# Start-up of the tensor engine: warm-up matmuls placed around the first two field gathers, and the weight wait moved ahead of them

A Trainium2 kernel in raw Bass, reviewed for correctness before it was run.

## The reference

~~~python
import numpy as np
import jax
import jax.numpy as jnp
def _softmax(x, axis=-1):
    return jax.nn.softmax(x, axis=axis)
def _gelu(x):
    return jax.nn.gelu(x, approximate=True)
def _silu(x):
    return jax.nn.silu(x)
def _sigmoid(x):
    return jax.nn.sigmoid(x)
def _layernorm(x, axis=-1, eps=1e-05):
    m = jnp.mean(x, axis=axis, keepdims=True)
    v = jnp.var(x, axis=axis, keepdims=True)
    return (x - m) / jnp.sqrt(v + eps)
def _scatter_add(tgt, idx, src, axis=0):
    return tgt.at[idx].add(src)
def _segment_sum(src, seg, n):
    return jax.ops.segment_sum(src, seg, n)
kernel_name = 'mk_dlrm_tower_d1_rec_r8_2c91ea'
def setup_inputs(seed: int=0):
    np.random.seed(seed)
    _w = jnp.asarray
    def _rec_inputs():
        import jax
        import jax.numpy as jnp
        _tk = jax.random.key(seed)
        dense_ctx = jax.random.normal(jax.random.fold_in(_tk, 190), (1024, 16), jnp.float32)
        ids = jnp.stack([jax.random.randint(jax.random.fold_in(_tk, 200 + f), (1024,), 0, v, jnp.int32) for f, v in enumerate([1250, 125000, 1000, 125000, 1000, 12500, 1250, 1000, 1000, 125000, 1000, 1000, 1250, 125000, 1000, 12500, 125000, 1000, 1250, 125000, 12500, 1000, 1250, 12500, 12500, 125000, 1000, 1000, 1000, 1250, 12500, 12500])], axis=1)
        tbl_0 = 0.05 * jax.random.normal(jax.random.fold_in(_tk, 500 + 0), (1250, 16), jnp.float32)
        tbl_1 = 0.05 * jax.random.normal(jax.random.fold_in(_tk, 500 + 1), (125000, 16), jnp.float32)
        tbl_2 = 0.05 * jax.random.normal(jax.random.fold_in(_tk, 500 + 2), (1000, 16), jnp.float32)
        tbl_3 = 0.05 * jax.random.normal(jax.random.fold_in(_tk, 500 + 3), (125000, 16), jnp.float32)
        tbl_4 = 0.05 * jax.random.normal(jax.random.fold_in(_tk, 500 + 4), (1000, 16), jnp.float32)
        tbl_5 = 0.05 * jax.random.normal(jax.random.fold_in(_tk, 500 + 5), (12500, 16), jnp.float32)
        tbl_6 = 0.05 * jax.random.normal(jax.random.fold_in(_tk, 500 + 6), (1250, 16), jnp.float32)
        tbl_7 = 0.05 * jax.random.normal(jax.random.fold_in(_tk, 500 + 7), (1000, 16), jnp.float32)
        tbl_8 = 0.05 * jax.random.normal(jax.random.fold_in(_tk, 500 + 8), (1000, 16), jnp.float32)
        tbl_9 = 0.05 * jax.random.normal(jax.random.fold_in(_tk, 500 + 9), (125000, 16), jnp.float32)
        tbl_10 = 0.05 * jax.random.normal(jax.random.fold_in(_tk, 500 + 10), (1000, 16), jnp.float32)
        tbl_11 = 0.05 * jax.random.normal(jax.random.fold_in(_tk, 500 + 11), (1000, 16), jnp.float32)
        tbl_12 = 0.05 * jax.random.normal(jax.random.fold_in(_tk, 500 + 12), (1250, 16), jnp.float32)
        tbl_13 = 0.05 * jax.random.normal(jax.random.fold_in(_tk, 500 + 13), (125000, 16), jnp.float32)
        tbl_14 = 0.05 * jax.random.normal(jax.random.fold_in(_tk, 500 + 14), (1000, 16), jnp.float32)
        tbl_15 = 0.05 * jax.random.normal(jax.random.fold_in(_tk, 500 + 15), (12500, 16), jnp.float32)
        tbl_16 = 0.05 * jax.random.normal(jax.random.fold_in(_tk, 500 + 16), (125000, 16), jnp.float32)
        tbl_17 = 0.05 * jax.random.normal(jax.random.fold_in(_tk, 500 + 17), (1000, 16), jnp.float32)
        tbl_18 = 0.05 * jax.random.normal(jax.random.fold_in(_tk, 500 + 18), (1250, 16), jnp.float32)
        tbl_19 = 0.05 * jax.random.normal(jax.random.fold_in(_tk, 500 + 19), (125000, 16), jnp.float32)
        tbl_20 = 0.05 * jax.random.normal(jax.random.fold_in(_tk, 500 + 20), (12500, 16), jnp.float32)
        tbl_21 = 0.05 * jax.random.normal(jax.random.fold_in(_tk, 500 + 21), (1000, 16), jnp.float32)
        tbl_22 = 0.05 * jax.random.normal(jax.random.fold_in(_tk, 500 + 22), (1250, 16), jnp.float32)
        tbl_23 = 0.05 * jax.random.normal(jax.random.fold_in(_tk, 500 + 23), (12500, 16), jnp.float32)
        tbl_24 = 0.05 * jax.random.normal(jax.random.fold_in(_tk, 500 + 24), (12500, 16), jnp.float32)
        tbl_25 = 0.05 * jax.random.normal(jax.random.fold_in(_tk, 500 + 25), (125000, 16), jnp.float32)
        tbl_26 = 0.05 * jax.random.normal(jax.random.fold_in(_tk, 500 + 26), (1000, 16), jnp.float32)
        tbl_27 = 0.05 * jax.random.normal(jax.random.fold_in(_tk, 500 + 27), (1000, 16), jnp.float32)
        tbl_28 = 0.05 * jax.random.normal(jax.random.fold_in(_tk, 500 + 28), (1000, 16), jnp.float32)
        tbl_29 = 0.05 * jax.random.normal(jax.random.fold_in(_tk, 500 + 29), (1250, 16), jnp.float32)
        tbl_30 = 0.05 * jax.random.normal(jax.random.fold_in(_tk, 500 + 30), (12500, 16), jnp.float32)
        tbl_31 = 0.05 * jax.random.normal(jax.random.fold_in(_tk, 500 + 31), (12500, 16), jnp.float32)
        _rk = jax.random.fold_in(_tk, 7)
        W_top1 = 0.0693375 * jax.random.normal(jax.random.fold_in(_tk, 801), (208, 512), jnp.float32)
        W_top2 = 0.0441942 * jax.random.normal(jax.random.fold_in(_tk, 802), (512, 256), jnp.float32)
        W_top3 = 0.0625 * jax.random.normal(jax.random.fold_in(_tk, 803), (256, 1), jnp.float32)
        b_top1 = jnp.zeros((512,), jnp.float32)
        b_top2 = jnp.zeros((256,), jnp.float32)
        return (dense_ctx, ids, tbl_0, tbl_1, tbl_2, tbl_3, tbl_4, tbl_5, tbl_6, tbl_7, tbl_8, tbl_9, tbl_10, tbl_11, tbl_12, tbl_13, tbl_14, tbl_15, tbl_16, tbl_17, tbl_18, tbl_19, tbl_20, tbl_21, tbl_22, tbl_23, tbl_24, tbl_25, tbl_26, tbl_27, tbl_28, tbl_29, tbl_30, tbl_31, W_top1, b_top1, W_top2, b_top2, W_top3)
    dense_ctx, ids, tbl_0, tbl_1, tbl_2, tbl_3, tbl_4, tbl_5, tbl_6, tbl_7, tbl_8, tbl_9, tbl_10, tbl_11, tbl_12, tbl_13, tbl_14, tbl_15, tbl_16, tbl_17, tbl_18, tbl_19, tbl_20, tbl_21, tbl_22, tbl_23, tbl_24, tbl_25, tbl_26, tbl_27, tbl_28, tbl_29, tbl_30, tbl_31, W_top1, b_top1, W_top2, b_top2, W_top3 = _rec_inputs()
    def _L0_rec_setup():
        import jax, jax.numpy as jnp
        import numpy as np
        B, M, D = (2048, 32, 16)
        LAYERS = [64, 64, 64]
        key = jax.random.key(seed)
        ks = jax.random.split(key, 4)
        inp = {'embeddings': jax.random.normal(ks[0], (B, M, D), dtype=jnp.float32)}
        hk_1 = M
        for i, hk in enumerate(LAYERS):
            scale = (2.0 / (M * hk_1 + hk)) ** 0.5
            inp[f'W{i}'] = jax.random.normal(ks[i + 1], (M, hk_1, hk), dtype=jnp.float32) * scale
            hk_1 = hk
        return inp
    _L0_rec_all = _L0_rec_setup()
    _L0_rec_in = {k: v for k, v in _L0_rec_all.items() if k in ('W0', 'W1', 'W2')}
    del _L0_rec_all
    return {'dense_ctx': dense_ctx, 'ids': ids, 'tbl_0': tbl_0, 'tbl_1': tbl_1, 'tbl_2': tbl_2, 'tbl_3': tbl_3, 'tbl_4': tbl_4, 'tbl_5': tbl_5, 'tbl_6': tbl_6, 'tbl_7': tbl_7, 'tbl_8': tbl_8, 'tbl_9': tbl_9, 'tbl_10': tbl_10, 'tbl_11': tbl_11, 'tbl_12': tbl_12, 'tbl_13': tbl_13, 'tbl_14': tbl_14, 'tbl_15': tbl_15, 'tbl_16': tbl_16, 'tbl_17': tbl_17, 'tbl_18': tbl_18, 'tbl_19': tbl_19, 'tbl_20': tbl_20, 'tbl_21': tbl_21, 'tbl_22': tbl_22, 'tbl_23': tbl_23, 'tbl_24': tbl_24, 'tbl_25': tbl_25, 'tbl_26': tbl_26, 'tbl_27': tbl_27, 'tbl_28': tbl_28, 'tbl_29': tbl_29, 'tbl_30': tbl_30, 'tbl_31': tbl_31, 'W_top1': W_top1, 'b_top1': b_top1, 'W_top2': W_top2, 'b_top2': b_top2, 'W_top3': W_top3, 'L0_rec_W0': _L0_rec_in['W0'], 'L0_rec_W1': _L0_rec_in['W1'], 'L0_rec_W2': _L0_rec_in['W2']}
def reference(dense_ctx, ids, tbl_0, tbl_1, tbl_2, tbl_3, tbl_4, tbl_5, tbl_6, tbl_7, tbl_8, tbl_9, tbl_10, tbl_11, tbl_12, tbl_13, tbl_14, tbl_15, tbl_16, tbl_17, tbl_18, tbl_19, tbl_20, tbl_21, tbl_22, tbl_23, tbl_24, tbl_25, tbl_26, tbl_27, tbl_28, tbl_29, tbl_30, tbl_31, W_top1, b_top1, W_top2, b_top2, W_top3, L0_rec_W0, L0_rec_W1, L0_rec_W2):
    import jax
    import jax.numpy as jnp
    def _L0_rec_ref(embeddings, W0, W1, W2):
        import jax, jax.numpy as jnp
        import numpy as np
        B, M, D = (2048, 32, 16)
        LAYERS = [64, 64, 64]
        x0 = embeddings
        xk = x0
        outs = []
        for W in (W0, W1, W2):
            xk = jax.nn.relu(jnp.einsum('bmd,bhd,mhk->bkd', x0, xk, W))
            outs.append(jnp.sum(xk, axis=2))
        return jnp.concatenate(outs, axis=1)
    e = jnp.stack([tbl_0[ids[:, 0]], tbl_1[ids[:, 1]], tbl_2[ids[:, 2]], tbl_3[ids[:, 3]], tbl_4[ids[:, 4]], tbl_5[ids[:, 5]], tbl_6[ids[:, 6]], tbl_7[ids[:, 7]], tbl_8[ids[:, 8]], tbl_9[ids[:, 9]], tbl_10[ids[:, 10]], tbl_11[ids[:, 11]], tbl_12[ids[:, 12]], tbl_13[ids[:, 13]], tbl_14[ids[:, 14]], tbl_15[ids[:, 15]], tbl_16[ids[:, 16]], tbl_17[ids[:, 17]], tbl_18[ids[:, 18]], tbl_19[ids[:, 19]], tbl_20[ids[:, 20]], tbl_21[ids[:, 21]], tbl_22[ids[:, 22]], tbl_23[ids[:, 23]], tbl_24[ids[:, 24]], tbl_25[ids[:, 25]], tbl_26[ids[:, 26]], tbl_27[ids[:, 27]], tbl_28[ids[:, 28]], tbl_29[ids[:, 29]], tbl_30[ids[:, 30]], tbl_31[ids[:, 31]]], axis=1)
    z = _L0_rec_ref(e, L0_rec_W0, L0_rec_W1, L0_rec_W2)
    z = z.reshape(z.shape[0], -1)
    h = jnp.concatenate([z, dense_ctx], axis=1)
    h = jnp.maximum(h @ W_top1 + b_top1, 0.0)
    h = jnp.maximum(h @ W_top2 + b_top2, 0.0)
    y = h @ W_top3
    return y
_drawn_inputs = setup_inputs
def setup_inputs(seed=0):
    import zlib
    import numpy as np
    out = dict(_drawn_inputs(seed))
    spreads = {'b_top1': (0.0, 2.0), 'b_top2': (0.0, 0.8)}
    factors = {'tbl_0': 8.0,
     'tbl_1': 8.0,
     'tbl_2': 8.0,
     'tbl_3': 8.0,
     'tbl_4': 8.0,
     'tbl_5': 8.0,
     'tbl_6': 8.0,
     'tbl_7': 8.0,
     'tbl_8': 8.0,
     'tbl_9': 8.0,
     'tbl_10': 8.0,
     'tbl_11': 8.0,
     'tbl_12': 8.0,
     'tbl_13': 8.0,
     'tbl_14': 8.0,
     'tbl_15': 8.0,
     'tbl_16': 8.0,
     'tbl_17': 8.0,
     'tbl_18': 8.0,
     'tbl_19': 8.0,
     'tbl_20': 8.0,
     'tbl_21': 8.0,
     'tbl_22': 8.0,
     'tbl_23': 8.0,
     'tbl_24': 8.0,
     'tbl_25': 8.0,
     'tbl_26': 8.0,
     'tbl_27': 8.0,
     'tbl_28': 8.0,
     'tbl_29': 8.0,
     'tbl_30': 8.0,
     'tbl_31': 8.0,
     'L0_rec_W0': 3.688,
     'L0_rec_W1': 8.0,
     'L0_rec_W2': 8.0,
     'dense_ctx': 7.483}
    for name, (base, spread) in spreads.items():
        noise = np.random.default_rng([zlib.crc32(name.encode()), seed]).standard_normal(out[name].shape)
        drawn = base * np.exp(spread * noise) if base else spread * noise
        out[name] = jnp.asarray(drawn.astype(out[name].dtype))
    for name, factor in factors.items():
        out[name] = (out[name] * factor).astype(out[name].dtype)
    return out
~~~

## The kernel before

This version passed the check below.

~~~python
import concourse.bass as bass
from concourse import mybir
from contextlib import ExitStack
COPIES = "CCCCDABDABDABDABCDABCDABCDABCD"
LIST_PARTS = ((0, 16, 0, 5, 3, 4), (0, 16, 1, 16, 4, 4), (0, 16, 0, 18, 4, 3), (0, 8, 1, 0, 1, 4), (8, 8, 1, 4, 3, 4))
LAYER0_TILES = (0, 1, 2, 3, 4)
MATES = 104
def field_of(copy):
    return 8 * "ABCD".index(COPIES[copy // 8]) + copy % 8
def cin_tower_kernel(nc, dense_t, ids, table, first_row, w_top1, b_top1, w_top2, b_top2, w_top3,
                     w0_in, w0_swapped_in, w1_in, w2_in, y_out):
    fp32, i32 = mybir.dt.float32, mybir.dt.int32
    ALU, ACT = mybir.AluOpType, mybir.ActivationFunctionType
    P = 128
    _, PERIODS, GATHERS = ids.shape
    FIELDS = len(first_row)
    EMB = table.shape[1]
    HID = w1_in.shape[2]
    CTX, BATCH = dense_t.shape
    TOP1, TOP2 = w_top1.shape[1], w_top2.shape[1]
    BT = BATCH // PERIODS
    HALF = 512
    N = 2 * HALF
    DH = EMB // 2
    QUAD = P // FIELDS
    EMBS = 2
    TILES = FIELDS // QUAD
    STEPS = 2 * TILES
    UNITS = TILES // 2
    L0 = len(LAYER0_TILES)
    RING0 = 3
    GROUPS = [(0, 4), (4, 4)]
    BUFFERS = 3
    LISTS = 3
    RING = 5
    YV = 96
    LENGTH = 8 * len(COPIES)
    LAST = PERIODS - 1
    def order(p):
        if p == 0:
            return [(1, 0, 0), (1, 0, 1), (2, 0, 0), (2, 0, 1)]
        if p == LAST:
            return [(2, p, 0), (2, p, 1)]
        first = [(1, 1, 0)] if p == 1 else []
        if p == LAST - 1:
            return [(1, p, 1), (1, LAST, 0), (2, p, 0), (1, LAST, 1), (2, p, 1)]
        return first + [(1, p, 1), (1, p + 1, 0), (2, p, 0), (2, p, 1)]
    ORDER = [seg for p in range(PERIODS) for seg in order(p)]
    def pair_no(layer, p, half, u):
        return ORDER.index((layer, p, half)) * UNITS + u
    FIELDS_AT = {(0, 0): 1, (0, 7): 2, (0, 13): 3}
    SUM0 = {(0, 7): [(k, 1) for k in range(L0)]}
    for p in range(1, PERIODS - 2):
        extra = UNITS if p == 1 else 0
        if p + 3 < PERIODS:
            FIELDS_AT[p, extra + 8] = p + 3
    for p in range(PERIODS - 2):
        for k in range(L0):
            at = (1, k + 2) if p == 0 else (p, (UNITS if p == 1 else 0) + 9 + k)
            SUM0.setdefault(at, []).append((k, p + 2))
    TOWER = [(0, 4), (4, 4), (8, 4), (12, 2), (14, 1), (15, 1)]
    TOWER_AT = {(5, 5): (0, 0), (6, 5): (0, 1), (7, 5): (0, 2), (8, 5): (0, 3),
                (9, 5): (1, 0), (10, 5): (1, 1), (11, 5): (1, 2), (12, 5): (1, 3),
                (13, 5): (2, 0), (13, 14): (2, 1), (14, 1): (2, 2), (14, 5): (2, 3),
                (14, 10): (3, 0), (14, 14): (3, 1), (14, 18): (3, 2),
                (15, 5): (4, 0), (15, 6): (4, 1), (15, 7): (4, 2)}
    def top1_stages(g):
        return 2 if TOWER[g][1] == 4 else 1
    def stages(g):
        return top1_stages(g) + 2
    def stages_before(g):
        return sum(stages(a) for a in range(g))
    def on_vector(q, k):
        return q < 2 or k == 0
    def made_before(q, k, vector):
        return sum(on_vector(a, b) == vector for a in range(q + 1) for b in range(L0) if (a, b) < (q, k))
    def slot(q, t):
        return q % BUFFERS * TILES + t
    def wait_for(eng, sem, value):
        if value > 0:
            eng.wait_ge(sem, value)
    with ExitStack() as ctx:
        def sb(name, shape, dt=fp32):
            return ctx.enter_context(nc.sbuf_tensor(name, shape, dt))
        def ps(name, shape):
            return ctx.enter_context(nc.psum_tensor(name, shape, fp32))
        def sem(name):
            return ctx.enter_context(nc.semaphore(name))
        w0 = sb("w0", [P, L0, HID])
        w1 = sb("w1", [P, STEPS, HID])
        w2 = sb("w2", [P, STEPS, HID])
        t1a = sb("t1a", [P, TOP1])
        t1b = sb("t1b", [HID + CTX, TOP1])
        t2 = sb("t2", [P, TOP1 // P, TOP2])
        t3 = sb("t3", [P, TOP2 // P])
        b1 = sb("b1", [P, TOP1 // P])
        b2 = sb("b2", [P, TOP2 // P])
        ident = sb("ident", [P, P])
        idx = sb("idx", [P, PERIODS, GATHERS], i32)
        emb = [sb(f"emb{n}", [P, GATHERS * EMB]) for n in range(EMBS)]
        rows = sb("rows", [P, BUFFERS * TILES, N])
        mates = sb("mates", [P, N])
        prod0 = sb("prod0", [P, RING0, N])
        prod = sb("prod", [P, RING, 2, N])
        base = prod0[:, 0, 0:GATHERS].bitcast(i32)
        x1 = [sb(f"x1{n}", [P, N]) for n in "ab"]
        zin12 = [sb(f"zin12{n}", [P, N]) for n in range(2)]
        zin3_field = sb("zin3_field", [HID + FIELDS, N])
        zin3, field = zin3_field[0:HID, :], zin3_field[HID:HID + FIELDS, :]
        za = sb("za", [P, BATCH])
        zb_yv = sb("zb_yv", [P, BATCH])
        zb, yv = zb_yv[0:HID + CTX, :], zb_yv[YV:YV + 1, :]
        h1 = sb("h1", [P, TOP1 // P, 4 * BT])
        h2 = sb("h2", [P, TOP2 // P, 4 * BT])
        w0_swapped = h1[:, :, :].rearrange("p m b -> p (m b)")[:, 0:L0 * HID].rearrange("p (t k) -> p t k", k=HID)
        x2 = [ps(f"x2{n}", [P, N]) for n in "ab"]
        acc = [ps(f"acc{n}", [P, HALF]) for n in "ab"]
        acc0 = ps("acc0", [P, HALF])
        spread = ps("spread", [P, HALF])
        tower = spread
        field_dram = nc.dram_tensor("field_dram", [LISTS, LENGTH, N], fp32, kind="Internal").ap()
        s_w0, s_w0sum, s_w12 = sem("s_w0"), sem("s_w0sum"), sem("s_w12")
        s_top, s_ctx = sem("s_top"), sem("s_ctx")
        s_idx, s_base, s_at = sem("s_idx"), sem("s_base"), sem("s_at")
        s_ident0, s_ident = sem("s_ident0"), sem("s_ident")
        s_gather = [sem(f"s_gather{n}") for n in range(EMBS)]
        s_turned, s_field, s_listed = sem("s_turned"), sem("s_field"), sem("s_listed")
        s_mates = sem("s_mates")
        s_rows = [sem(f"s_rows{g}") for g in range(len(GROUPS))]
        s_first = [sem(f"s_first{t}") for t in range(UNITS)]
        s_prod0v, s_prod0p = sem("s_prod0v"), sem("s_prod0p")
        s_prod, s_used = sem("s_prod"), sem("s_used")
        s_l0 = sem("s_l0")
        s_x1 = [sem(f"s_x1{n}") for n in "ab"]
        s_x2 = [sem(f"s_x2{n}") for n in "ab"]
        s_z1, s_z2, s_z3 = sem("s_z1"), sem("s_z2"), sem("s_z3")
        s_za, s_zb = sem("s_za"), sem("s_zb")
        s_tower, s_act, s_y = sem("s_tower"), sem("s_act"), sem("s_y")
        def tower_cols(g):
            first, count = TOWER[g]
            return slice(first * BT, (first + count) * BT)
        def acc_of(layer, p):
            return acc0 if (layer, p) == (2, LAST) else acc[p % 2]
        block = ctx.enter_context(nc.Block())
        @block.sync
        def _(sp):
            def list_fields(q):
                sp.wait_ge(s_field, q + 1)
                if q >= LISTS:
                    sp.wait_ge(s_prod, pair_no(1, q - LISTS, 0, UNITS - 1) + 1)
                for j, count, half, first, step, times in LIST_PARTS:
                    to = bass.AP(field_dram.tensor, (q % LISTS * LENGTH + first * 8) * N,
                                 [[HALF, 2 * count], [step * 8 * N, times], [1, HALF]])
                    part = bass.AP(zin3_field[:, :].tensor, (HID + 2 * j) * N + half * HALF,
                                   [[N, 2 * count], [0, times], [1, HALF]])
                    sp.dma_start(to, part).then_inc(s_listed, 16)
                sp.wait_ge(s_listed, (q + 1) * len(LIST_PARTS) * 16)
            def mates_in(q):
                wait_for(sp, s_prod0v, made_before(q, 0, True))
                wait_for(sp, s_prod0p, made_before(q, 0, False))
                part = bass.AP(field_dram.tensor, (q % LISTS * LENGTH + MATES) * N, [[N, P], [1, N]])
                sp.dma_start(mates[:, :], part).then_inc(s_mates, 16)
            def spread_rows(q, t, count, done):
                part = bass.AP(field_dram.tensor, (q % LISTS * LENGTH + t) * N, [[N, P], [1, count * N]])
                to = slot(q, t)
                sp.dma_start(rows[:, to:to + count, :], part).then_inc(done, 16)
            def rows_in(q, g):
                t, count = GROUPS[g]
                if q >= BUFFERS:
                    sp.wait_ge(s_prod, pair_no(2, q - BUFFERS, 1, (t + count) // 2 - 1) + 1)
                wait_for(sp, s_rows[g], (q - 1) * 16)
                spread_rows(q, t, count, s_rows[g])
            sp.dma_start(idx[:, :, :], ids).then_inc(s_idx, 16)
            sp.dma_start(w0[:, :, :], w0_in).then_inc(s_w0, 16)
            sp.dma_start(w0_swapped, w0_swapped_in).then_inc(s_w0, 16)
            for w, w_in in ((w1, w1_in), (w2, w2_in)):
                sp.dma_start(w[:, :, :], w_in).then_inc(s_w12, 16)
            sp.dma_start(t1a[:, :], w_top1[0:P, :]).then_inc(s_top, 16)
            sp.dma_start(t1b[:, :], w_top1[P:, :]).then_inc(s_top, 16)
            sp.dma_start(t2[:, :, :], w_top2.rearrange("(t p) n -> p t n", p=P)).then_inc(s_top, 16)
            sp.dma_start(t3[:, :], w_top3.rearrange("(t p) o -> p (t o)", p=P),
                         allow_slow_non_contiguous=True).then_inc(s_top, 16)
            sp.dma_start(b1[:, :], b_top1.rearrange("(t p) -> p t", p=P),
                         allow_slow_non_contiguous=True).then_inc(s_top, 16)
            sp.dma_start(b2[:, :], b_top2.rearrange("(t p) -> p t", p=P),
                         allow_slow_non_contiguous=True).then_inc(s_top, 16)
            sp.dma_start(zb[HID:HID + CTX, :], dense_t).then_inc(s_ctx, 16)
            list_fields(0)
            mates_in(0)
            for h in range(UNITS):
                spread_rows(0, 2 * h, 2, s_first[h])
            for q in range(1, PERIODS):
                list_fields(q)
                mates_in(q)
                for g in range(len(GROUPS)):
                    rows_in(q, g)
            for g in range(len(TOWER)):
                sp.wait_ge(s_act, stages_before(g + 1))
                sp.dma_start(y_out[tower_cols(g), :].rearrange("b o -> o b"), yv[:, tower_cols(g)]).then_inc(s_y, 16)
            sp.wait_ge(s_y, len(TOWER) * 16)
        @block.gpsimd
        def _(pool):
            nc.gpsimd.memset(ident[:, :], 0.0).then_inc(s_ident0, 1)
            pool.wait_ge(s_ident0, 1)
            nc.gpsimd.affine_select(out=ident[:, :], in_=ident[:, :], compare_op=ALU.not_equal, fill=1.0,
                                    base=0, pattern=[[-1, P]], channel_multiplier=1).then_inc(s_ident, 1)
            def gather(q):
                wait_for(pool, s_turned, q - EMBS + 1)
                for j in range(GATHERS):
                    pool.indirect_dma_start(
                        out=emb[q % EMBS][:, j * EMB:(j + 1) * EMB], out_offset=None, in_=table,
                        in_offset=bass.IndirectOffsetOnAxis(ap=idx[:, q, j:j + 1], axis=0)
                    ).then_inc(s_gather[q % EMBS], 16)
            def product0(q, k):
                t = LAYER0_TILES[k]
                if k == 1:
                    pool.drain()
                    pool.wait_ge(s_mates, (q + 1) * 16)
                    pool.wait_ge(s_rows[0], q * 16)
                if t == GROUPS[1][0]:
                    pool.wait_ge(s_rows[1], q * 16)
                wait_for(pool, s_l0, q * L0 + k - RING0 + 1)
                nc.gpsimd.tensor_tensor(prod0[:, (q * L0 + k) % RING0, :], rows[:, slot(q, t), :], mates[:, :],
                                        ALU.mult).then_inc(s_prod0p, 1)
            pool.wait_ge(s_at, 1)
            for q in range(3):
                gather(q)
            for q in range(2, PERIODS):
                if q + 1 < PERIODS:
                    gather(q + 1)
                for k in range(1, L0):
                    product0(q, k)
        @block.vector
        def _(dve):
            for f, row in enumerate(first_row):
                part = slice(f // GATHERS * BT, (f // GATHERS + 1) * BT)
                last = nc.vector.memset(base[part, f % GATHERS:f % GATHERS + 1], row)
            last.then_inc(s_base, 1)
            dve.wait_ge(s_base, 1)
            dve.wait_ge(s_idx, 16)
            base_row = base.rearrange("q (o j) -> q o j", o=1).to_broadcast([P, PERIODS, GATHERS])
            nc.vector.tensor_tensor(idx[:, :, :], idx[:, :, :], base_row, ALU.add).then_inc(s_at, 1)
            dve.wait_ge(s_w0, 32)
            nc.vector.tensor_tensor(w0[:, :, :], w0[:, :, :], w0_swapped, ALU.add).then_inc(s_w0sum, 1)
            def rows_wait(q, t):
                if q == 0:
                    if t % 2 == 0:
                        dve.wait_ge(s_first[t // 2], 16)
                else:
                    for g, (start, _) in enumerate(GROUPS):
                        if t == start:
                            dve.wait_ge(s_rows[g], q * 16)
            def product0(q, k):
                t = LAYER0_TILES[k]
                if k == 0:
                    dve.wait_ge(s_mates, (q + 1) * 16)
                rows_wait(q, t)
                wait_for(dve, s_l0, q * L0 + k - RING0 + 1)
                nc.vector.tensor_tensor(prod0[:, (q * L0 + k) % RING0, :], rows[:, slot(q, t), :], mates[:, :],
                                        ALU.mult).then_inc(s_prod0v, 1)
            def outer(layer, p, half, u):
                n = pair_no(layer, p, half, u)
                t = 2 * u
                if layer == 1 and half == 0:
                    rows_wait(p, t)
                if u == 0:
                    dve.wait_ge((s_x1 if layer == 1 else s_x2)[half], p + 1)
                wait_for(dve, s_used, n - RING + 1)
                at = slot(p, t)
                x = (x1 if layer == 1 else x2)[half]
                xs = x[:, :].rearrange("q (o n) -> q o n", o=1).to_broadcast([P, 2, N])
                nc.vector.tensor_tensor(prod[:, n % RING, :, :], rows[:, at:at + 2, :], xs, ALU.mult).then_inc(s_prod, 1)
            def sum_d(to, z, done):
                nc.vector.tensor_reduce(to, z[:, :].rearrange("k (b d) -> k b d", d=EMB),
                                        mybir.AxisListType.X, ALU.add).then_inc(done, 1)
            def sum12(p):
                dve.wait_ge(s_z1, p + 1)
                dve.wait_ge(s_z2, p + 1)
                sum_d(za[:, p * BT:(p + 1) * BT], zin12[p % 2], s_za)
            def sum3(p):
                dve.wait_ge(s_z3, p + 1)
                sum_d(zb[0:HID, p * BT:(p + 1) * BT], zin3, s_zb)
            for k in range(L0):
                product0(0, k)
            for p in range(PERIODS):
                for layer, q, half in order(p):
                    if (layer, half) == (2, 0) and 0 < p < LAST:
                        sum3(p - 1)
                        if p + 2 < PERIODS:
                            product0(p + 2, 0)
                    for u in range(UNITS):
                        outer(layer, q, half, u)
                    if (layer, q, half) == (1, 0, 1):
                        for k in range(L0):
                            product0(1, k)
                    if (layer, q, half) == (2, 0, 1):
                        product0(2, 0)
                    if (layer, half) == (2, 0):
                        if p == LAST:
                            sum3(p - 1)
                        sum12(p)
            sum3(LAST)
        @block.tensor
        def _(pe):
            def turn_fields(q, towers):
                wait_for(pe, s_field, q)
                wait_for(pe, s_act, towers)
                pe.wait_ge(s_gather[q % EMBS], (q // EMBS + 1) * GATHERS * 16)
                by_d = emb[q % EMBS][:, :].rearrange("b (n d) -> b d n", d=DH)
                for d in range(DH):
                    part = slice(d % QUAD * FIELDS, (d % QUAD + 1) * FIELDS)
                    mm = nc.tensor.matmul(spread[part, d // QUAD * P:(d // QUAD + 1) * P], by_d[:, d, :], ident[:, :],
                                          start=True, stop=True)
                mm.then_inc(s_turned, 1)
            def contract(to, w, operand, first, last):
                for c in range(2):
                    mm = nc.tensor.matmul(to[c * HID:(c + 1) * HID, :], w, operand[:, c * HALF:(c + 1) * HALF],
                                          start=first, stop=last)
                return mm
            def layer0(k, q):
                if on_vector(q, k):
                    pe.wait_ge(s_prod0v, made_before(q, k, True) + 1)
                else:
                    pe.wait_ge(s_prod0p, made_before(q, k, False) + 1)
                if k == 0:
                    wait_for(pe, s_x1[1], q)
                contract(acc0, w0[:, k, :], prod0[:, (q * L0 + k) % RING0, :], k == 0, k == L0 - 1).then_inc(s_l0, 1)
            def outer(layer, p, half, u):
                n = pair_no(layer, p, half, u)
                pe.wait_ge(s_prod, n + 1)
                if (half, u) == (0, 0):
                    if (layer, p) == (2, LAST):
                        pe.wait_ge(s_x1[1], PERIODS)
                    elif layer == 1:
                        wait_for(pe, s_z3, p - 1)
                    else:
                        pe.wait_ge(s_z2, p + 1)
                for i in range(2):
                    step = half * TILES + 2 * u + i
                    mm = contract(acc_of(layer, p), (w1 if layer == 1 else w2)[:, step, :], prod[:, n % RING, i, :],
                                  step == 0, step == STEPS - 1)
                mm.then_inc(s_used, 1)
            def tower_step(g, stage, fields):
                first, count = TOWER[g]
                width = count * BT
                cols = tower_cols(g)
                parts = TOP1 // P // top1_stages(g)
                wait_for(pe, s_act, stages_before(g) + stage)
                pe.wait_ge(s_field, fields)
                if stage == 0:
                    pe.wait_ge(s_za, first + count)
                    pe.wait_ge(s_zb, first + count)
                if stage < top1_stages(g):
                    for j in range(parts):
                        m = slice((parts * stage + j) * P, (parts * stage + j + 1) * P)
                        to = tower[:, j * width:(j + 1) * width]
                        nc.tensor.matmul(to, t1a[:, m], za[:, cols], start=True, stop=False)
                        mm = nc.tensor.matmul(to, t1b[:, m], zb[:, cols], start=False, stop=True)
                elif stage == top1_stages(g):
                    for j in range(TOP2 // P):
                        for k in range(TOP1 // P):
                            mm = nc.tensor.matmul(tower[:, j * width:(j + 1) * width], t2[:, k, j * P:(j + 1) * P],
                                                  h1[:, k, 0:width], start=(k == 0), stop=(k == TOP1 // P - 1))
                else:
                    for k in range(TOP2 // P):
                        mm = nc.tensor.matmul(tower[0:1, 0:width], t3[:, k:k + 1], h2[:, k, 0:width],
                                              start=(k == 0), stop=(k == TOP2 // P - 1))
                mm.then_inc(s_tower, 1)
            pe.wait_ge(s_ident, 1)
            turn_fields(0, 0)
            pe.wait_ge(s_w0sum, 1)
            for k in range(L0):
                layer0(k, 0)
            pe.wait_ge(s_w12, 32)
            pe.wait_ge(s_top, 6 * 16)
            pe.wait_ge(s_ctx, 16)
            towers, turned = 0, 1
            for p in range(PERIODS):
                for i in range(len(order(p)) * UNITS):
                    layer, q, half = order(p)[i // UNITS]
                    outer(layer, q, half, i % UNITS)
                    if (p, i) in FIELDS_AT:
                        turn_fields(FIELDS_AT[p, i], towers)
                        turned += 1
                    for k, q in SUM0.get((p, i), []):
                        layer0(k, q)
                    if (p, i) in TOWER_AT:
                        g, stage = TOWER_AT[p, i]
                        tower_step(g, stage, turned)
                        towers += 1
            for stage in range(stages(len(TOWER) - 1)):
                tower_step(len(TOWER) - 1, stage, turned)
        @block.scalar
        def _(act):
            def fields_out(q):
                act.wait_ge(s_turned, q + 1)
                wait_for(act, s_listed, q * len(LIST_PARTS) * 16)
                by_d = field[:, :].rearrange("n (f g d b) -> n d g f b", f=2, g=DH // QUAD, b=BT)
                turned = spread[:, 0:2 * P].rearrange("q (g f b) -> q g f b", f=2, b=BT)
                for d in range(QUAD):
                    last = nc.scalar.activation(by_d[:, d, :, :, :], turned[d * FIELDS:(d + 1) * FIELDS, :, :, :], ACT.Copy)
                last.then_inc(s_field, 1)
            def relu_twice(to, src, done):
                for h in range(2):
                    for c in range(2):
                        last = nc.scalar.activation(to[h * HID:(h + 1) * HID, c * HALF:(c + 1) * HALF],
                                                    src[c * HID:(c + 1) * HID, :], ACT.Relu)
                last.then_inc(done, 1)
            def relu_changed_over(to, src, done):
                for block in range(P // FIELDS):
                    for c in range(2):
                        of = c * HID + (block + 1) % 2 * FIELDS
                        last = nc.scalar.activation(to[block * FIELDS:(block + 1) * FIELDS, c * HALF:(c + 1) * HALF],
                                                    src[of:of + FIELDS, :], ACT.Relu)
                last.then_inc(done, 1)
            def relu_once(to, src, done):
                by_d = to.rearrange("k (b d) -> k d b", d=EMB)
                for c in range(2):
                    half = src[c * HID:(c + 1) * HID, :].rearrange("k (d b) -> k d b", b=BT)
                    last = nc.scalar.activation(by_d[:, c * DH:(c + 1) * DH, :], half, ACT.Relu)
                last.then_inc(done, 1)
            def relu1(q):
                act.wait_ge(s_l0, (q + 1) * L0)
                if q >= 1:
                    act.wait_ge(s_prod, pair_no(1, q - 1, 0, UNITS - 1) + 1)
                relu_twice(x1[0], acc0, s_x1[0])
                if q >= 2:
                    act.wait_ge(s_za, q - 1)
                relu_once(zin12[q % 2][0:HID, :], acc0, s_z1)
            def relu1_changed_over(q):
                if q >= 1:
                    act.wait_ge(s_prod, pair_no(1, q - 1, 1, UNITS - 1) + 1)
                relu_changed_over(x1[1], acc0, s_x1[1])
            def relu2(p):
                act.wait_ge(s_used, pair_no(1, p, 1, UNITS - 1) + 1)
                if p >= 1:
                    act.wait_ge(s_prod, pair_no(2, p - 1, 0, UNITS - 1) + 1)
                relu_twice(x2[0], acc[p % 2], s_x2[0])
                if p >= 1:
                    act.wait_ge(s_prod, pair_no(2, p - 1, 1, UNITS - 1) + 1)
                relu_changed_over(x2[1], acc[p % 2], s_x2[1])
                relu_once(zin12[p % 2][HID:P, :], acc[p % 2], s_z2)
            def relu3(p):
                act.wait_ge(s_used, pair_no(2, p, 1, UNITS - 1) + 1)
                wait_for(act, s_zb, p)
                relu_once(zin3, acc_of(2, p), s_z3)
            def tower_step(g, stage):
                width = TOWER[g][1] * BT
                parts = TOP1 // P // top1_stages(g)
                act.wait_ge(s_tower, stages_before(g) + stage + 1)
                if stage < top1_stages(g):
                    for j in range(parts):
                        m = parts * stage + j
                        done = nc.scalar.activation(h1[:, m, 0:width], tower[:, j * width:(j + 1) * width], ACT.Relu,
                                                    bias=b1[:, m:m + 1])
                elif stage == top1_stages(g):
                    for j in range(TOP2 // P):
                        done = nc.scalar.activation(h2[:, j, 0:width], tower[:, j * width:(j + 1) * width], ACT.Relu,
                                                    bias=b2[:, j:j + 1])
                else:
                    done = nc.scalar.activation(yv[:, tower_cols(g)], tower[0:1, 0:width], ACT.Copy)
                done.then_inc(s_act, 1)
            fields_out(0)
            relu1(0)
            relu1_changed_over(0)
            act.wait_ge(s_top, 6 * 16)
            for p in range(PERIODS):
                if p > 0:
                    relu3(p - 1)
                for i in range(len(order(p)) * UNITS):
                    layer, q, half = order(p)[i // UNITS]
                    if i % UNITS == UNITS - 1:
                        if (layer, half) == (1, 1) and 0 < q < LAST:
                            relu1_changed_over(q + 1)
                        if (layer, half) == (1, 1):
                            relu2(q)
                    if (p, i) in FIELDS_AT:
                        fields_out(FIELDS_AT[p, i])
                    for k, n in SUM0.get((p, i), []):
                        if k == L0 - 1:
                            relu1(n)
                            if n == 1:
                                relu1_changed_over(n)
                    if (p, i) in TOWER_AT:
                        tower_step(*TOWER_AT[p, i])
            relu3(LAST)
            for stage in range(stages(len(TOWER) - 1)):
                tower_step(len(TOWER) - 1, stage)
def kernel(**inputs):
    import numpy as np
    import concourse.bacc as bacc
    from concourse.bass_utils import run_bass_kernel_spmd
    nc = bacc.Bacc("TRN2", target_bir_lowering=False, num_devices=1)
    given = dict(inputs)
    given["dense_t"] = np.asarray(given.pop("dense_ctx")).T
    fields = np.asarray(given["ids"]).shape[1]
    tables = [np.asarray(given.pop(f"tbl_{f}")) for f in range(fields)]
    given["table"] = np.concatenate(tables)
    first_row = [sum(len(t) for t in tables[:f]) for f in range(fields)]
    given["ids"] = np.asarray(given["ids"]).reshape(16, 64, 2, 16).transpose(2, 1, 0, 3).reshape(128, 16, 16)
    p, s = np.arange(128)[:, None], np.arange(16)[None, :]
    m = np.array([[field_of(a + t) for t in range(8)] for a in range(128)])
    h = p % 32 + 32 * ((p // 32 + s // 8) % 2)
    for name in ("L0_rec_W1", "L0_rec_W2"):
        given[name] = np.asarray(given[name])[np.tile(m, 2), h]
    w0 = np.asarray(given.pop("L0_rec_W0"))
    given["w0"], given["w0_swapped"] = np.zeros((2, 128, len(LAYER0_TILES), w0.shape[2]), w0.dtype)
    seen = set()
    for k, tile in enumerate(LAYER0_TILES):
        for q in range(128):
            a, b = field_of(q + MATES), m[q, tile]
            if (a, b) not in seen:
                given["w0"][q, k] = w0[a, b]
                if a != b:
                    given["w0_swapped"][q, k] = w0[b, a]
                seen |= {(a, b), (b, a)}
    assert len(seen) == w0.shape[0] * w0.shape[1]
    arrays, aps = {}, {}
    for name, value in given.items():
        a = np.ascontiguousarray(value)
        arrays[f"in_{name}"] = a
        aps[name] = nc.dram_tensor(f"in_{name}", a.shape, mybir.dt.from_np(a.dtype), kind="ExternalInput").ap()
    batch = inputs["ids"].shape[0]
    y = nc.dram_tensor("out_y", (batch, 1), mybir.dt.float32, kind="ExternalOutput").ap()
    cin_tower_kernel(nc, aps["dense_t"], aps["ids"], aps["table"], first_row,
                     aps["W_top1"], aps["b_top1"], aps["W_top2"], aps["b_top2"], aps["W_top3"],
                     aps["w0"], aps["w0_swapped"], aps["L0_rec_W1"], aps["L0_rec_W2"], y)
    return run_bass_kernel_spmd(nc, [arrays], core_ids=[0]).results[0]["out_y"]
~~~

## The change

The tensor engine sits idle while the first embedding gathers arrive, so its clock is still throttled when real work begins. The change issues discarded 512-column matmuls on the loaded `w1` weights, paced by the progress of the gathers for periods 0 and 1, to keep the array busy until layer 0 starts. Their result goes to the accumulator `acc[1]`, which the first real group on that bank starts afresh. The `s_w12` wait moves to the front because the warm-up reads `w1`.

~~~diff
--- before.py
+++ after.py
@@ -365,14 +365,20 @@
                     for k in range(TOP2 // P):
                         mm = nc.tensor.matmul(tower[0:1, 0:width], t3[:, k:k + 1], h2[:, k, 0:width],
                                               start=(k == 0), stop=(k == TOP2 // P - 1))
                 mm.then_inc(s_tower, 1)
+            def warm_up(q, first, last):
+                for j in range(first, last):
+                    pe.wait_ge(s_gather[q], (j + 1) * 16)
+                    nc.tensor.matmul(acc[1][0:HID, :], w1[:, 0, :], w1[:, 0:HALF // HID, :], start=True, stop=True)
+            pe.wait_ge(s_w12, 32)
+            warm_up(0, 2, 14)
             pe.wait_ge(s_ident, 1)
             turn_fields(0, 0)
+            warm_up(1, 0, 12)
             pe.wait_ge(s_w0sum, 1)
             for k in range(L0):
                 layer0(k, 0)
-            pe.wait_ge(s_w12, 32)
             pe.wait_ge(s_top, 6 * 16)
             pe.wait_ge(s_ctx, 16)
             towers, turned = 0, 1
             for p in range(PERIODS):
~~~

## The check

The check is the build for the chip, then a run in the instruction-level simulator with its race detector on. The run must end, and the outputs must be finite and agree with the reference within bounds. The ways it can end:

A. it passes
B. a data race: two accesses to the same memory (SBUF, PSUM or DRAM) that nothing orders, a PSUM bank conflict among them
C. a semaphore race: a wait that different increments can meet, or an increment or clear that is not ordered with a wait and can change what the wait sees
D. deadlock or hang: instructions wait on each other for ever, whether the build finds the cycle, the simulator stops, or the run times out
E. NaN or inf turns up in an output or on the way
F. wrong values: finite, but they differ from the reference by more than the check allows
G. a read of memory that was never written or still holds another tile's data, or an access out of bounds
H. the build refuses the kernel: no space, an operand or instruction that the hardware rules do not allow, or a check of the builder such as low-precision accumulation
I. the chip stops the program with an error

## The review, before the run

**Pacing waits on `s_gather`.** This is the riskiest part. `gather(q)` issues 16 indirect DMAs in a row, each with `.then_inc(s_gather[q % EMBS], 16)`, and no wait stands between them. Before the change, the only wait on these semaphores was `(q // EMBS + 1) * GATHERS * 16`: 256 for `gather(0)` on `s_gather[0]` and 256 for `gather(1)` on `s_gather[1]`. At that total every increment has to have arrived. The next gather on the same semaphore is held by `wait_for(pool, s_turned, q - EMBS + 1)`, so the total cannot be met by other DMAs.

The change adds `pe.wait_ge(s_gather[q], (j + 1) * 16)`. `warm_up(0, 2, 14)` waits for 48, 64, ..., 224, and `warm_up(1, 0, 12)` waits for 16, 32, ..., 192. Up to 16 DMAs can be in flight on the semaphore. The value 48 can come from any three of them, or from partial engine completions of more than three. The Trainium skill's DMA page says that completion is not FIFO and that DMAs in flight sharing one semaphore can fill each other's counts. Issuing all of them from Pool does not order their completions.

The matmul reads nothing that the gather wrote, so the values stay right whichever increments arrive. A detector that judges the wait itself still sees one that different increments can meet.

The rest of the kernel avoids this form. The `s_first` loads have one semaphore each. `rows_in` waits for `(q - 1) * 16` before it reuses `s_rows[g]`. `s_top`, `s_w0`, `s_w12`, `s_listed` and `s_y` are waited on only at totals of what has been issued. `mates_in` is held by products that already waited for the previous load.

**`w1`.** The warm-up reads `w1[:, 0, :]` and `w1[:, 0:8, :]`. `pe.wait_ge(s_w12, 32)` now stands before it and covers both increments. Nothing writes `w1` later. Safe.

**`acc[1]`.** Only PE touches this bank at this point. The first real use is layer 1 of period 1, whose step 0 has `start=True` for both 64-partition halves, so the leftover is overwritten. ScalarE reads `acc[1]` only after `s_used` for that group. PE writes complete in program order. Safe.

**Other banks.** The `start=True` clears bits in the bank of `acc[1]` only. `spread` and `acc0` are separate 512-column fp32 allocations, each one full bank. Safe.

**Deadlock.** SP issues the `w1` and `w2` loads before any wait. Pool waits for `s_at`, which needs only the index load and VectorE's own memsets and add. `gather(0)` and `gather(1)` need no turn. `gather(2)` needs `s_turned >= 1`, and PE reaches that after a wait of at most 256 on `s_gather[0]`. `warm_up(1, 0, 12)` needs 192 of the 256 that `gather(1)` gives without help. No cycle.

**Counts.** The warm-up matmuls carry no increment, so `s_turned`, `s_l0`, `s_used` and `s_tower` keep their values. The moved `s_w12` wait still precedes every `outer`.

**Shapes.** The stationary operand is 128 by 64. The moving operand is 8 by 64, which is 512 columns, and the output is 64 by 512 in fp32, one bank. The moving operand has two free dimensions against one in the output, and the element counts agree. A refusal is possible but unlikely.

**Numerics.** `w1` holds finite drawn weights and the products are discarded. No output changes.

The place that deserves the least trust is the partial wait in `warm_up`, first met at `s_gather[0] >= 48`.

A: 0.17
B: 0.03
C: 0.73
D: 0.01
E: 0.01
F: 0.01
G: 0.01
H: 0.02
I: 0.01

Forecast: C

## The result

The version failed with a semaphore race.

~~~text
SemaphoreRace: PE (I-2100) waits for semaphore $110 s_gather0 >= 48, which can be met by Pool (I-344) (incremented it to 16), Pool (I-347) (incremented it to 32), Pool (I-350) (incremented it to 48) and also by Pool (I-383) (incremented it to 224), Pool (I-386) (incremented it to 240), Pool (I-389) (incremented it to 256): on hardware the wait may pass after either.
~~~

## The repair

A later version passed the same check. Against the failing version:

~~~diff
--- before.py
+++ after.py
@@ -366,15 +366,14 @@
                         mm = nc.tensor.matmul(tower[0:1, 0:width], t3[:, k:k + 1], h2[:, k, 0:width],
                                               start=(k == 0), stop=(k == TOP2 // P - 1))
                 mm.then_inc(s_tower, 1)
-            def warm_up(q, first, last):
-                for j in range(first, last):
-                    pe.wait_ge(s_gather[q], (j + 1) * 16)
+            def warm_up(times):
+                for _ in range(times):
                     nc.tensor.matmul(acc[1][0:HID, :], w1[:, 0, :], w1[:, 0:HALF // HID, :], start=True, stop=True)
             pe.wait_ge(s_w12, 32)
-            warm_up(0, 2, 14)
+            warm_up(14)
             pe.wait_ge(s_ident, 1)
             turn_fields(0, 0)
-            warm_up(1, 0, 12)
+            warm_up(14)
             pe.wait_ge(s_w0sum, 1)
             for k in range(L0):
                 layer0(k, 0)
~~~

## Why

The fault is the wait in the new helper, `pe.wait_ge(s_gather[q], (j + 1) * 16)`. It asks for part of a total that many unordered DMAs add up to.

`gather(0)` issues 16 indirect DMAs from Pool in one loop. Each ends in `.then_inc(s_gather[q % EMBS], 16)`, and nothing in the loop waits between them. `wait_for(pool, s_turned, q - EMBS + 1)` has value -1 for q = 0, so it emits nothing. All 16 may therefore be in flight on `s_gather[0]` together.

The call `warm_up(0, 2, 14)` starts at j = 2, so its first wait is for 3 * 16 = 48. Counted in issue order, the first three DMAs bring the semaphore to 16, 32 and 48. As DMAs may finish in any order, the last three, or any other three, could supply the same 48.

The tool's message says this. It names six Pool instructions, three apart within each group of three; counted in steps of three, I-344 to I-389 is 16 places. I-344, I-347 and I-350 are the first three, and I-383, I-386 and I-389 are the last three, which would otherwise reach 224, 240 and 256. The wait may pass after either set, so its meaning is not fixed.

The old wait in `turn_fields`, `(q // EMBS + 1) * GATHERS * 16`, does not have this fault. For q = 0 it is 256, which only all 16 increments reach. `gather(2)`, the next user of `s_gather[0]`, waits for `s_turned >= 1`, which comes after that wait on PE. No later DMA can stand in for an earlier one.

The repair deletes the `wait_ge` and the parameters that fed it. `warm_up(times)` now issues its matmuls back to back. This cures the fault, as no partial wait on either gather semaphore is left. The matmuls read only `w1`, and `pe.wait_ge(s_w12, 32)` still stands in front of them, so no data dependence is lost. What goes is the pacing: the matmuls no longer wait for the gathers' DMAs one by one.

The number of matmuls also changes, from 12 and 12 (j = 2..13 and j = 0..11) to 14 and 14. That has nothing to do with the race. The moved `s_w12` wait is the same in both versions.

The evidence leaves some things open. The message names only the wait for 48. The remaining waits, 64 to 224 on `s_gather[0]` and 16 to 192 on `s_gather[1]`, have the same form, but no run shows them reported one by one. Keeping the pacing with one semaphore per DMA would also fix the meaning of each wait; that is not run. No timing is shown, so whether unpaced matmuls keep the array as warm is unknown.

## On a chip

On a chip the wait could pass at a moment other than the intended one, since the Trainium skill's page "DMA: Bandwidth & Descriptors" says that an intermediate value of a DMA semaphore does not tell which bytes have landed. By the code no output would change, because the warm-up matmuls read `w1` and not the gathered rows, `turn_fields` still waits for the full count, and `acc[1]` is restarted by its first real group; only the pacing of the warm-up could shift, and no chip run is shown.

## The review in hindsight

The review forecast the right letter and named the very wait that the tool reported, "first met at `s_gather[0] >= 48`".

The deciding step was to set the increments against the wait: 16 DMAs issued "in a row" with no wait between them, a full count of 256, and a partial wait for 48 that "can come from any three of them". It then kept two questions apart. The matmul reads nothing that the gather wrote, so the values are safe, yet the wait itself still has more than one way to be met. Stopping at the first answer would have led to a forecast of a pass.

Comparing the other DMA semaphores in the kernel, which are waited on at totals, given one load each, or held until the previous load is in, showed that the new wait was the odd one out. The checks of `w1` and `acc[1]` agree with the passing repair, which keeps the matmul line and the moved `s_w12` wait. The repair does not test the deadlock argument about the pacing waits, as it deletes them. No real flaw stands out.

## What to carry to other kernels

When a change adds a wait on a DMA semaphore, count how many DMAs may be in flight on it at that point. If nothing waits between them, a wait for less than everything issued can be met by different sets of them, even when one engine issued them all in order.

The checker judges the wait itself, so a wait used only to pace harmless work can still fail the build-and-simulate check. Check whether the wait can be for the full total, with no later DMA on that semaphore issued before it passes, whether each DMA in flight can have its own semaphore, or whether the pacing can go because no data depends on it.
